# A change to a kernel

A Trainium2 kernel in raw Bass. Each change is traced through the code before it is run; then its result is given, and at the end why.

## The inputs

From the reference program:

~~~python
kernel_name = 'mk_flamingo_gated_d2_seqx_r4_d79ab9'
~~~

The reference program's inputs, by name, type and shape:

~~~text
x: float32 [16, 256, 256]
ctx_1024: float32 [16, 77, 256]
mask_Bx1xSxS2_if1: int32 [16, 1, 256, 77]
mask_1x1xSxS2_ik0: int32 [1, 1, 256, 77]
g_xattn: float32 [2]
g_ffn: float32 [2]
L0_xattn_Wq: float32 [256, 256]
L0_xattn_Wk: float32 [256, 256]
L0_xattn_Wv: float32 [256, 256]
L0_xattn_Wo: float32 [256, 256]
L0_xattn_bo: float32 [256]
L0_ffn_gate_w: float32 [8, 256]
L0_ffn_gate_up_w: float32 [8, 2048, 256]
L0_ffn_down_w: float32 [8, 256, 1024]
L1_xattn_wq_w: float32 [256, 256]
L1_xattn_wq_b: float32 [256]
L1_xattn_wk_w: float32 [256, 256]
L1_xattn_wk_b: float32 [256]
L1_xattn_wv_w: float32 [256, 256]
L1_xattn_wv_b: float32 [256]
L1_xattn_wo_w: float32 [256, 256]
L1_xattn_wo_b: float32 [256]
L1_ffn_w_freq_real: float32 [256, 256]
L1_ffn_w_freq_imag: float32 [256, 256]
L1_ffn_bias: float32 [256]
~~~

## The kernel

This version passes the check below. Parts that the changes do not touch are left out, as marked.

~~~python
from contextlib import ExitStack
import numpy as np
import concourse.bass as bass
from concourse import mybir
F32 = mybir.dt.float32
F16 = mybir.dt.float16
BF16 = mybir.dt.bfloat16
I32 = mybir.dt.int32
U32 = mybir.dt.uint32
ALU = mybir.AluOpType
ACT = mybir.ActivationFunctionType
AX = mybir.AxisListType.X
P = 128
NB, S, D = 16, 256, 256
S2 = 77
H, DH = 16, 16
KC = D // P
QT = S // P
HC = H // KC
E, F = 8, 1024
FC = F // P
TILES = 2 * NB + E
CAP = NB * S + S
SCALE = 64.0
INV = 1.0 / SCALE
BIG = 2.0 ** 100
EPS = 1e-5
ROOT = 0.25
# ... lines 29 to 34 left out
C_ID, C_UT, C_ONE, C_SEL, C_IOTA, C_BASE, C_MH = 0, 128, 256, 384, 392, 400, 408
C_END = C_MH + H * S2
# ... lines 37 to 42 left out
        self.layer, self._half = layer, half
# ... lines 44 to 46 left out
def at(layer, i):
    return Batch(layer, i, i // 2, i % 2)
# ... lines 49 to 60 left out
class Chain:
    def __init__(self, eng, sem, per, i, wait=None):
        self.eng, self.sem, self.per, self.i, self.k = eng, sem, per, i, 0
        self.wait = wait or type(eng).wait_ge
    def link(self, ins):
        self.k += 1
        assert self.k <= self.per, self.sem
        ins.then_inc(self.sem, 1)
        self.wait(self.eng, self.sem, self.i * self.per + self.k)
    def end(self):
        assert self.k == self.per, (self.k, self.per)
def build(nc, a, out):
# ... lines 73 to 76 left out
    x1_d = nc.dram_tensor("x1_scratch", (NB * S, D), F32, kind="Internal").ap()
    xs_d = nc.dram_tensor("expert_in", (E * CAP, D), F32, kind="Internal").ap()
    ys_d = nc.dram_tensor("expert_out", (TILES * S, D), F32, kind="Internal").ap()
    def rows(dram, start):
        return dram[bass.ds(start, S), :].rearrange("(p t) d -> p t d", t=QT)
# ... lines 82 to 84 left out
    with ExitStack() as ctx:
        def sb(name, shape, dt):
            return ctx.enter_context(nc.sbuf_tensor(name, shape, dt))
        def sem(name):
            return ctx.enter_context(nc.semaphore(name))
# ... lines 90 to 93 left out
        cst = sb("cst", [P, C_END], F32)
# ... lines 95 to 104 left out
        we_flat = sb("we", [P, 2, 3 * 2 * 2048], F16)
        we = we_flat[:].rearrange("p b (k i n) -> p b k i n", k=3, i=2)
# ... lines 107 to 178 left out
        shift = sb("shift", [P, E], F32)
        slotx = sb("slotx", [P, NB * QT * 2], F32)
        slott = sb("slott", [P, NB * QT * 2], F32)
        slotz = sb("slotz", [P, NB * QT * 2], F32)
        tbl = sb("tbl", [1, 2 * E + 1], I32)
        zeros = sb("zeros", [P, QT, D], F32)
        wes = sb("wes", [P, 1, 2048], F32)
# ... lines 186 to 209 left out
        s.root = sem("root")
# ... lines 211 to 229 left out
        s.maxima = sem("maxima")
# ... lines 231 to 233 left out
        s.weights = sem("weights")
# ... lines 235 to 274 left out
        s.root_after_step = sem("root_after_step")
        s.combine_step = sem("combine_step")
        s.places_recalled = sem("places_recalled")
        s.padding_zeroed = sem("padding_zeroed")
        s.tiles_counted = sem("tiles_counted")
# ... lines 280 to 285 stand in the diff
        s.tile_high = sem("tile_high")
        s.tile_low = sem("tile_low")
        s.gate_up = sem("gate_up")
        s.gelu = sem("gelu")
        s.product = sem("product")
# ... lines 291 to 295 left out
        s.count_step = sem("count_step")
        used = []
        def wait_apart(eng, which, value):
            eng.wait_ge(which, value)
            if not isinstance(value, int):
# ... lines 301 to 304 left out
                else:
                    eng.tensor_tensor(cell[0:1, n:n + 1], cell[0:1, 1:2], cell[0:1, 1:2], ALU.add)
# ... lines 307 to 317 left out
        def weights_low(eng, b, g):
            if eng is nc.gpsimd:
                wait_apart(eng, s.weights, b.n * GP + g + 1)
            else:
                eng.wait_ge(s.weights, b.n * GP + g + 1)
            eng.tensor_tensor(pr[0:S2, g % 4, 1], pr32[0:S2, g % 2], pr[0:S2, g % 4, 0],
                              ALU.subtract).then_inc(low_done(b, g)[0], 1)
        block = ctx.enter_context(nc.Block())
        @block.sync
        def _(sp):
            def load(b):
                src = (x_d, x1_d)[b.layer]
                sp.dma_start(xin[:, b.par], rows(src, b.i * S)).then_inc(s_xin[b.par], 16)
                msk = rows(m0_d, b.i * S) if b.layer == 0 else rows(m1_d, 0)
                sp.dma_start(mraw[:, b.par], msk).then_inc(s_xin[b.par], 16)
            load(at(0, 0))
            sp.dma_start(cst[:], a["consts"]).then_inc(s.consts_in, 16)
# ... lines 335 to 353 left out
            def step0(b, front, tail, pre, ld):
# ... lines 355 to 358 left out
            def keep(b):
                sp.wait_ge(s.row_update, b.n + 1)
                sp.dma_start(rows(x1_d, b.i * S), x1[:, b.par]).then_inc(s_x1st[b.par], 16)
            free_and_load(at(0, 2))
            sp.wait_ge(s.pool_setup, 8)
            for k in range(5):
                n = TILES * S // P // 5
                dst = ys_d.rearrange("(k p t) d -> k p t d", k=5, p=P)[k]
                sp.dma_start(dst, zeros[:, 0:1].to_broadcast([P, n, D])).then_inc(s.table_zeroed, 16)
            steps(sp, 0, step0)
            keep(at(0, 15))
            for k in range(2):
                sp.wait_ge(s_x1st[k], 16 * (NB // 2))
            sp.wait_ge(s.tiles_counted, 1)
            for k in range(2):
                sp.wait_ge(s_scat[k], 64 * (NB // 2))
            sp.wait_ge(s.padding_zeroed, 16 * E)
            with sp.Fori(0, E) as e:
                t0 = sp.value_load(tbl[0:1, bass.ds(e, 1)], min_val=0, max_val=TILES)
                t1 = sp.value_load(tbl[0:1, bass.ds(e + 1, 1)], min_val=1, max_val=TILES)
                with sp.Fori(t0, t1) as g:
                    sp.wait_ge(s.tile_turned, g + 1)
                    row = tile_row(e, g, t0)
                    sp.dma_start(xs, rows(xs_d, row)).then_inc(s.tile_in, 16)
            tend = sp.value_load(tbl[0:1, E:E + 1], min_val=1, max_val=TILES)
            sp.wait_ge(s.tile_turned, tend + 1)
            sp.dma_start(xs, rows(xs_d, 0)).then_inc(s.tile_in, 16)
            def step1(b, front, tail, pre, ld):
# ... lines 387 to 390 left out
            def store(b):
                sp.wait_ge(s.final_rows, b.i + 1)
                sp.dma_start(rows(out_d, b.i * S), ob[:, b.par]).then_inc(s_ost[b.par], 16)
            for i in range(3):
                free_and_load(at(1, i))
            steps(sp, 1, step1)
            store(at(1, 15))
            for k in range(2):
                sp.wait_ge(s_ost[k], 16 * (NB // 2))
# ... lines 400 to 406 stand in the diff
                pool.tensor_tensor(we[:, par, part, 1], stage, we[:, par, part, 0],
                                   ALU.subtract).then_inc(s.expert_weights, 1)
            def fetch(expert, part):
                if part < 2:
                    src = a["guT"][bass.ds(expert * D + part * P, P), :]
                else:
                    src = a["dnT"][bass.ds(expert * F, F), :].rearrange("(c p) n -> p c n", p=P)
                dst = wes[:, 0] if part < 2 else wes[:, 0].rearrange("p (c n) -> p c n", c=FC)
                pool.dma_start(dst, src).then_inc(s.expert_weights_in, 16)
            def ln_root(kind, count, done, b):
                ch = Chain(pool, (s.root_step, s.root_after_step)[kind], 1, b.n)
                wait_apart(pool, done, b.n + 1)
                ch.link(pool.tensor_scalar(ve[:, kind], mv[:, kind, :, 1], EPS, 1.0, ALU.add, ALU.mult))
                pool.tensor_tensor(rstd[:, kind], ve[:, kind], mhalf[:], ALU.pow).then_inc(count, 1)
            def base(b):
# ... lines 422 to 424 left out
                if not (isinstance(b.n, int) and b.n < 2):
                    pool.wait_ge(s.row_update, b.n - 1)
                pool.tensor_tensor(xb[:, b.par], xin[:, b.par],
                                   bias[:, b.layer].unsqueeze(1).to_broadcast([P, QT, D]),
                                   ALU.add).then_inc(s.residual_base, 1)
# ... lines 430 to 432 left out
            def root(b):
                ln_root(0, s.root, s.variance, b)
            def kdiag(b, k):
                if k == 0:
                    wait_apart(pool, s.keys_out, b.n + 1)
                    if not (isinstance(b.n, int) and b.n < 1):
                        wait_apart(pool, s.keys_diagonal, 2 * b.n)
                    pool.tensor_copy(kp[:, 0], kf[:]).then_inc(s.keys_split, 1)
                else:
                    pool.wait_ge(s.keys_split, 2 * b.n + 1)
                    pool.tensor_tensor(kp[:, 1], kf[:], kp[:, 0], ALU.subtract).then_inc(s.keys_split, 1)
                pool.wait_ge(s.keys_split, 2 * b.n + (k + 1))
                if k == 0 and not (isinstance(b.n, int) and b.n < 2):
                    pool.wait_ge(s.scores, GP * (b.n - 1))
                for c in range(KC):
                    ins = pool.tensor_tensor(
                        kbd[:, b.par, k, c],
                        kp[:, k, c].unsqueeze(1).to_broadcast([P, HC, S2]),
                        cst[:, C_SEL:C_SEL + HC].unsqueeze(2).to_broadcast([P, HC, S2]), ALU.mult)
                ins.then_inc(s.keys_diagonal, 1)
            def scatter(b, t):
                if t == 0:
                    wait_apart(pool, s.placed, b.i + 1)
                for k in range(2):
                    pool.indirect_dma_start(
                        out=xs_d, out_offset=bass.IndirectOffsetOnAxis(
                            ap=slot[:, b.par, 2 * t + k:2 * t + k + 1], axis=0),
                        in_=h2[:, b.par, t], in_offset=None).then_inc(s_scat[b.par], 16)
            def gather(b):
                wait_apart(pool, s.places_recalled, b.i + 1)
                for t in range(QT):
                    for k in range(2):
                        pool.indirect_dma_start(
                            out=yg[:, b.par, t, k], out_offset=None, in_=ys_d,
                            in_offset=bass.IndirectOffsetOnAxis(
                                ap=slot[:, b.par, 2 * t + k:2 * t + k + 1], axis=0)).then_inc(s_gat[b.par], 16)
            def residual3(b):
                pool.wait_ge(s.row_update, b.n + 1)
                if not (isinstance(b.i, int) and b.i < 2):
                    pool.wait_ge(s.final_rows, b.i - 1)
                pool.tensor_tensor(x3b[:, b.par], x1[:, b.par],
                                   bias[:, 2].unsqueeze(1).to_broadcast([P, QT, D]),
                                   ALU.add).then_inc(s.final_base, 1)
            def step(b, front, tail, pre, ld):
# ... lines 477 to 482 stand in the diff
                if ld and b.layer == 1:
                    gather(b.after(3))
                if tail:
                    ln_root(1, s.root_after, s.variance_after, pv)
                if tail and b.layer == 1:
                    residual3(pv)
                if late:
                    scatter(b.after(-2), 1)
                if pre:
                    root(b.after(2))
                w_low(b, 5)
                w_low(b, 6)
# ... lines 495 to 506 stand in the diff
            pool.memset(bm[:], 0.0).then_inc(s.pool_setup, 1)
            pool.memset(nfT[:], 0.0).then_inc(s.pool_setup, 1)
            pool.memset(bqz[:], 0.0).then_inc(s.pool_setup, 1)
            pool.memset(vaug[:, :, 0], 1.0).then_inc(s.pool_setup, 1)
            pool.memset(vaug[:, :, 1], 0.0).then_inc(s.pool_setup, 1)
            pool.wait_ge(s.pool_setup, 8)
            pool.wait_ge(s.consts_in, 16)
            pool.wait_ge(s.dve_setup, 3)
            root(at(0, 0))
            kdiag(at(0, 0), 0)
            kdiag(at(0, 0), 1)
# ... lines 518 to 534 stand in the diff
                    pool.wait_ge(s.expert_weights, chunk)
                    if not first and part == 0:
                        gone = pool.value_load(tbl[0:1, bass.ds(e - 1, 1)], min_val=1, max_val=TILES)
                        pool.wait_ge(s.down, gone * FC + FC)
                    fetch(e, part)
                    wait_apart(pool, s.expert_weights_in, (chunk + 1) * 16)
                    weights(chunk, part, par)
            expert(1, 1, True)
            with pool.Fori(1, E // 2) as pair:
                expert(pair * 2, 0)
                expert(pair * 2 + 1, 1)
# ... lines 546 to 554 stand in the diff
            root(at(1, 1))
            steps(pool, 1, step)
            ln_root(1, s.root_after, s.variance_after, at(1, 15))
            residual3(at(1, 15))
        @block.scalar
        def _(act):
            def h_hi(b):
                act.wait_ge(s.normed_turned, b.n + 1)
                act.activation(hT[:, 0], b_t[:].rearrange("p (c n) -> p c n", c=KC),
                               ACT.Copy).then_inc(s.normed_high, 1)
            def h_norm(b):
                act.wait_ge(s.query_scale, b.n + 1)
                if not (isinstance(b.n, int) and b.n < 1):
                    act.wait_ge(s.normed_turned, b.n)
                for t in range(QT):
                    ins = act.activation(h[:, t], xin[:, b.par, t], ACT.Identity,
                                         bias=nq[:, t:t + 1], scale=rq[:, t:t + 1])
                ins.then_inc(s.normed, 1)
            def h2_norm(b):
                act.wait_ge(s.after_shift, b.n + 1)
                if b.layer == 0:
                    if not (isinstance(b.i, int) and b.i < 2):
                        act.wait_ge(s_scat[b.par], b.own * 64)
                else:
                    if not (isinstance(b.i, int) and b.i < 2):
                        act.wait_ge(s.normed_after_turned, b.n - 1)
                for t in range(QT):
                    ins = act.activation(h2[:, b.par, t], x1[:, b.par, t], ACT.Identity,
                                         bias=nr[:, t:t + 1], scale=rstd[:, 1, t:t + 1])
                ins.then_inc(s.normed_after, 1)
            def q_hi(b):
                act.wait_ge(s.queries, b.n + 1)
                if not (isinstance(b.n, int) and b.n < 2):
                    act.wait_ge(s.scores, GP * (b.n - 1))
                act.activation(qT[:, b.par, 0], b_proj[:].rearrange("p (c n) -> p c n", c=KC),
                               ACT.Copy, scale=INV).then_inc(s.queries_high, 1)
            def k_out(b):
                act.wait_ge(s.keys_values, b.n + 1)
                if not (isinstance(b.n, int) and b.n < 1):
                    act.wait_ge(s.keys_split, 2 * b.n)
                for c in range(KC):
                    ins = act.activation(kf[:, c], b_small[:, c * S2:(c + 1) * S2], ACT.Identity,
                                         bias=bkq[:, c:c + 1] if b.layer else 0.0, scale=INV)
                ins.then_inc(s.keys_out, 1)
            def m_out(b):
                act.wait_ge(s.mask_turned, b.n + 1)
                act.activation(mrhs[:], b_top[0:MK, 384:512].bitcast(BF16), ACT.Copy).then_inc(s.mask_ready, 1)
            def expo(b, g):
                act.wait_ge(s.scores, b.n * GP + g + 1)
                if not (isinstance(b.n, int) and b.n * GP + g < 2):
                    act.wait_ge(*(low_done(b, g - 2) if g >= 2 else low_done(b.after(-1), g - 2 + GP)))
                if not (isinstance(b.n, int) and b.n * GP + g < 4):
                    act.wait_ge(s.weighted_values, b.n * GP + (g - 3))
                act.activation(pr32[0:S2, g % 2], b_s[g % 2][0:S2, :], ACT.Exp, scale=ROOT)
                act.activation(pr[0:S2, g % 4, 0], b_s[g % 2][0:S2, :], ACT.Exp,
                               scale=ROOT).then_inc(s.weights, 1)
            def v_hi(b):
                act.wait_ge(s.values_out, b.n + 1)
                if not (isinstance(b.n, int) and b.n < 2):
                    act.wait_ge(s.weighted_values, GP * (b.n - 1))
                act.activation(vaug[0:S2, b.par, 0, :, 0:DH], v32[0:S2], ACT.Copy).then_inc(s.values_high, 1)
            def tail_out(b):
                act.wait_ge(s.normed_after_turned, b.n + 1)
                src = b_t[:].rearrange("p (c n) -> p c n", c=KC)
                dst = h2T[:] if b.layer == 0 else h2s[:, 0]
                act.activation(dst, src, ACT.Copy).then_inc(s.normed_after_high, 1)
            def a_hi(b):
# ... lines 622 to 627 stand in the diff
                if tail:
                    a_hi(pv)
                expo(b, 1)
                if front:
                    v_hi(nx)
                expo(b, 2)
                if front:
                    h_hi(nx)
                expo(b, 3)
                expo(b, 4)
                if front:
                    q_hi(nx)
# ... lines 640 to 643 left out
                    tail_out(pv)
                expo(b, 6)
                expo(b, 7)
                if pre:
                    h_norm(b.after(2))
                if front:
# ... lines 650 to 655 stand in the diff
                if k == 0:
                    act.wait_ge(s.attention_weights_in, 16 * NW)
                act.activation(wat[:, k, 0].rearrange("p c n -> p (c n)"), wst[:, k], ACT.Copy,
                               scale=SCALE).then_inc(s.act_setup, 1)
            act.wait_ge(s.context_in, 16)
            act.activation(ctxs[:, 0], ctx32, ACT.Copy).then_inc(s.act_setup, 1)
            act.wait_ge(s.pool_setup, 6)
            act.activation(bqz[0:1, 0], bqrow[0:1, :], ACT.Copy, scale=SCALE).then_inc(s.act_setup, 1)
            for k in range(2):
                act.wait_ge(s.fourier_product, k + 1)
                act.activation(afT[:, k], b_f[k][:].rearrange("p (c n) -> p c n", c=KC),
                               ACT.Copy).then_inc(s.fourier_read, 1)
            act.wait_ge(s.fourier_product, 3)
            act.activation(mf[:, 0], b_f[2][:].rearrange("p (c n) -> p c n", c=KC), ACT.Copy,
                           scale=SCALE / D).then_inc(s.fourier_read, 1)
            h_norm(at(0, 0))
            h_hi(at(0, 0))
            k_out(at(0, 0))
            v_hi(at(0, 0))
            q_hi(at(0, 0))
            k_out(at(0, 1))
            h_norm(at(0, 1))
            m_out(at(0, 0))
            steps(act, 0, step)
# ... lines 680 to 688 stand in the diff
                               ACT.Copy).then_inc(s.tile_high, 1)
            act.wait_ge(s.credits_given, 1)
            act.wait_ge(s.table_zeroed, 16 * 5)
            x_hi(0)
            with act.Fori(0, E) as e:
                t0 = act.value_load(tbl[0:1, bass.ds(e, 1)], min_val=0, max_val=TILES)
                t1 = act.value_load(tbl[0:1, bass.ds(e + 1, 1)], min_val=1, max_val=TILES)
                with act.Fori(t0, t1) as g:
                    for fc in range(FC):
                        act.wait_ge(s.gate_up, g * FC + (fc + 1))
                        act.wait_ge(s.product, g * FC + (fc + 7))
                        act.activation(ge[:, fc % 2], bank[1 + fc % 3][:, 0:S], ACT.Gelu,
                                       scale=INV).then_inc(s.gelu, 1)
                    x_hi(g + 1)
                    act.wait_ge(s.down, g * FC + 2 * FC)
                    act.wait_ge(s.expert_rows_stored, g * 16 + 16)
                    for t in range(QT):
                        act.activation(ysb[:, t], bank[4 + t][:, 0:D], ACT.Copy,
                                       scale=INV).then_inc(s.expert_rows, 1)
                    act.wait_ge(s.expert_rows, g * 2 + 4)
                    act.dma_start(rows(ys_d, g * S), ysb).then_inc(s.expert_rows_stored, 16)
            h_norm(at(1, 0))
            h_hi(at(1, 0))
            act.wait_ge(s.unmasked_turned, 1)
            act.activation(nfT[0:1, :], b_top[0:1, 384:512].bitcast(BF16), ACT.Copy).then_inc(s.unmasked_ready, 1)
            k_out(at(1, 0))
            v_hi(at(1, 0))
            q_hi(at(1, 0))
            k_out(at(1, 1))
            h_norm(at(1, 1))
            m_out(at(1, 0))
            steps(act, 1, step)
            a_hi(at(1, 15))
            h2_norm(at(1, 15))
            tail_out(at(1, 15))
        @block.vector
        def _(dve):
            def stats(kind, src, sem_done, b, par):
                ch = Chain(dve, (s.stats_step, s.stats_after_step)[kind], 1, b.n, wait_apart)
                dve.bn_stats(st[:, kind, 0], src[:, par, 0])
                ch.link(dve.bn_stats(st[:, kind, 1], src[:, par, 1]))
                dve.bn_aggr(mv[:, kind, 0], st[:, kind, 0])
                dve.bn_aggr(mv[:, kind, 1], st[:, kind, 1]).then_inc(sem_done, 1)
            def pre_stats(b):
                dve.wait_ge(s_xin[b.par], 32 * (b.half + 1))
                if b.layer == 1:
                    dve.wait_ge(s_gat[b.par], b.own * 64 + 64)
                    dve.tensor_copy(wcur[:, b.par], wtok[:, bass.ds(b.i, 1)].rearrange(
                        "p o t k -> p (o t k)")).then_inc(s.combine_step, 1)
                    dve.wait_ge(s.combine_step, b.i * 3 + 1)
                    for k in range(2):
                        for t in range(QT):
                            ins = dve.scalar_tensor_tensor(
                                xin[:, b.par, t], yg[:, b.par, t, k],
                                wcur[:, b.par, 2 * t + k:2 * t + k + 1], xin[:, b.par, t],
                                ALU.mult, ALU.add)
# ... lines 745 to 747 left out
                if b.layer == 1:
                    dve.tensor_copy(zeros[:, 0, 0:1], wcur[:, b.par, 0:1]).then_inc(s.experts_added, 1)
            def mask_flags(b):
                ch = Chain(dve, s.mask_step, 3, b.n)
                ch.link(dve.tensor_scalar(eqf[:], mraw[:, b.par], 0, None, ALU.is_equal))
                ch.link(dve.tensor_reduce(full[:], eqf[:], AX, ALU.min))
                dve.tensor_scalar(nbig[:], full[:], BIG, -BIG, ALU.mult, ALU.add)
                ch.link(dve.tensor_scalar(nf[:], full[:], -1.0, 1.0, ALU.mult, ALU.add))
            def mask_rows(b, first=False):
                if not first:
                    dve.wait_ge(s.mask_turned, b.n)
                dve.tensor_tensor(bm[:, :, 0:S2], eqf[:],
                                  nbig[:].unsqueeze(2).to_broadcast([P, QT, S2]), ALU.mult)
            def pre_norm(b, first=False):
                ch = Chain(dve, s.norm_step, 1, b.n)
                dve.wait_ge(s.root, b.n + 1)
                if not first:
                    dve.wait_ge(s.normed, b.n)
                ch.link(dve.tensor_tensor(rq[:], rstd[:, 0], nf[:], ALU.mult))
                dve.scalar_tensor_tensor(nq[:], mv[:, 0, :, 0], -1.0, rq[:],
                                         ALU.mult, ALU.mult).then_inc(s.query_scale, 1)
            def low(dst, hi, src, done, hi_done, n, scale):
                dve.wait_ge(hi_done, n + 1)
                dve.scalar_tensor_tensor(dst, src[:].rearrange("p (c n) -> p c n", c=KC), scale, hi,
                                         ALU.mult, ALU.subtract).then_inc(done, 1)
            def v_out(b):
                dve.wait_ge(s.keys_out, b.n + 1)
                if not (isinstance(b.n, int) and b.n < 1):
                    dve.wait_ge(s.values_low, b.n)
                dst = v32[0:S2]
                src = b_small[0:S2, 160:416].rearrange("p (h d) -> p h d", h=H)
                if b.layer == 0:
                    dve.tensor_scalar(dst, src, INV, None, ALU.mult).then_inc(s.values_out, 1)
                else:
                    dve.scalar_tensor_tensor(dst, src, INV,
                                             bias[0:S2, 3].rearrange("p (h d) -> p h d", h=H),
                                             ALU.mult, ALU.add).then_inc(s.values_out, 1)
            def v_low(b):
                dve.wait_ge(s.values_high, b.n + 1)
                dve.tensor_tensor(vaug[0:S2, b.par, 1, :, 0:DH], v32[0:S2], vaug[0:S2, b.par, 0, :, 0:DH],
                                  ALU.subtract).then_inc(s.values_low, 1)
# ... lines 789 to 791 left out
            def maxima(b, g):
                dve.wait_ge(s.top_scores, b.n * GP + g + 1)
                t, q = g // 4, g % 4
                dve.tensor_reduce(bm[:, t, MROW + 4 * q:MROW + 4 * q + 4],
                                  a_place(g).rearrange("p (h k) -> p h k", h=4),
                                  AX, ALU.max).then_inc(s.maxima, 1)
            def normalise(b):
                dve.wait_ge(s.weighted_values, GP * (b.n + 1))
                if not (isinstance(b.n, int) and b.n < 1):
                    dve.wait_ge(s.attended_turned, b.n)
                ch = Chain(dve, s.attended_step, 1, b.n)
# ... lines 803 to 805 left out
                for t in range(QT):
                    ins = dve.tensor_tensor(att[:, t].rearrange("p (h d) -> p h d", h=H), o[t][:, :, 0:DH],
                                            rden[:, t].unsqueeze(2).to_broadcast([P, H, DH]), ALU.mult)
                ins.then_inc(s.attended, 1)
            def residual(b):
# ... lines 811 to 815 left out
                elif not (isinstance(b.i, int) and b.i < 2):
                    dve.wait_ge(s.final_base, b.i - 1)
                gate = tgs[:, b.layer:b.layer + 1]
                dve.scalar_tensor_tensor(x1[:, b.par], b_proj[:].rearrange("p (t n) -> p t n", t=QT), gate,
                                         xb[:, b.par], ALU.mult, ALU.add).then_inc(s.row_update, 1)
                dve.wait_ge(s.row_update, b.n + 1)
                stats(1, x1, s.variance_after, b, b.par)
            def renorm(b):
                dve.wait_ge(s.root_after, b.n + 1)
                dve.scalar_tensor_tensor(nr[:], mv[:, 1, :, 0], -1.0, rstd[:, 1],
                                         ALU.mult, ALU.mult).then_inc(s.after_shift, 1)
            def route(b):
                ch = Chain(dve, s.route_step, 5, b.i, wait_apart)
                dve.wait_ge(s.logits, b.i + 1)
                ch.link(dve.tensor_copy(lg[:], b_proj[:, 0:QT * E].rearrange("p (t e) -> p t e", t=QT)))
                dve.max(top[:, 0], lg[:, 0])
                ch.link(dve.max(top[:, 1], lg[:, 1]))
                dve.max_index(topi[:, 0], top[:, 0], lg[:, 0])
                ch.link(dve.max_index(topi[:, 1], top[:, 1], lg[:, 1]))
                dve.tensor_tensor(gap[:, bass.ds(b.i, 1)].rearrange("p o t -> p (o t)"),
                                  top[:, :, 1], top[:, :, 0], ALU.subtract)
                ch.link(dve.tensor_copy(topf[:], topi[:]))
                for k in range(2):
                    ins = dve.tensor_tensor(oh[:, :, k],
                                            cst[:, C_IOTA:C_IOTA + E].unsqueeze(1).to_broadcast([P, QT, E]),
                                            topf[:, :, k:k + 1].to_broadcast([P, QT, E]), ALU.is_equal)
                ch.link(ins)
                dve.tensor_tensor(pick[:], oh[:, :, 0], oh[:, :, 1], ALU.add).then_inc(s.picked, 1)
                ch.end()
            def place(b):
                ch = Chain(dve, s.place_step, 4, b.i)
                dve.wait_ge(s.prefix, b.i + 1)
                ch.link(dve.tensor_tensor(rank[:], b_proj[:, 16:32].rearrange("p (t e) -> p t e", t=QT),
                                          carry[:].unsqueeze(1).to_broadcast([P, QT, E]), ALU.add))
                dve.tensor_tensor(carry[:], carry[:], b_proj[:, 32:40], ALU.add)
                for k in range(2):
                    ins = dve.tensor_tensor(sel2[:, :, k], oh[:, :, k], rank[:], ALU.mult)
                ch.link(ins)
                ch.link(dve.tensor_reduce(slotf[:], sel2[:], AX, ALU.add))
                if not (isinstance(b.i, int) and b.i < 2):
                    dve.wait_ge(s_scat[b.par], b.own * 64)
                ch.link(dve.tensor_copy(slot[:, b.par], slotf[:].rearrange("p t k -> p (t k)")))
                dve.tensor_copy(slots[:, bass.ds(b.i, 1)].rearrange("p o k -> p (o k)"),
                                slot[:, b.par]).then_inc(s.placed, 1)
                ch.end()
            def recall(b):
                if not (isinstance(b.i, int) and b.i < 2):
                    dve.wait_ge(s_gat[b.par], b.own * 64)
                dve.tensor_copy(slot[:, b.par],
                                slots[:, bass.ds(b.i, 1)].rearrange("p o k -> p (o k)")).then_inc(s.places_recalled, 1)
            def finish(b):
                dve.wait_ge(s.fourier_out, b.i + 1)
                dve.wait_ge(s.final_base, b.i + 1)
                if not (isinstance(b.i, int) and b.i < 2):
                    dve.wait_ge(s_ost[b.par], b.own * 16)
                dve.scalar_tensor_tensor(ob[:, b.par], b_proj[:].rearrange("p (t n) -> p t n", t=QT),
                                         tgs[:, 3:4], x3b[:, b.par], ALU.mult, ALU.add).then_inc(s.final_rows, 1)
# ... lines 873 to 880 left out
            def step(b, front, tail, pre, ld):
                nx, pv = b.after(1), b.after(-1)
# ... lines 883 to 888 left out
                if front:
                    v_low(nx)
                w_low(b, 2)
                if front:
                    front_low(nx)
                if tail:
                    residual(pv)
                w_low(b, 3)
                w_low(b, 4)
                if tail:
# ... lines 899 to 909 stand in the diff
                if pre and b.layer == 0:
                    mask_flags(b.after(2))
                if front:
                    maxima(nx, 2)
                    maxima(nx, 3)
# ... lines 915 to 920 left out
                if front:
                    maxima(nx, 4)
                    maxima(nx, 5)
                if pre:
                    pre_norm(b.after(2))
                if front:
                    maxima(nx, 6)
                w_low(b, 7)
                if front:
                    maxima(nx, 7)
                normalise(b)
                if tail and b.layer == 0:
                    place(pv)
                if pre:
# ... lines 935 to 940 stand in the diff
            dve.tensor_copy(oneb[:], cst[:, C_ONE:C_ONE + P])
            dve.tensor_copy(carry[:], cst[:, C_BASE:C_BASE + E])
            dve.tensor_copy(mhead[:], cst[0:MK, C_MH:C_END].rearrange("p (h k) -> p h k", h=H)).then_inc(s.consts_in, 1)
            dve.wait_ge(s.act_setup, 1)
            dve.tensor_scalar(tgs[:], tg[:], INV, None, ALU.mult)
            for k, g in ((0, 0), (1, 1), (2, 3)):
                dve.tensor_scalar(bias[:, k], bias[:, k], tg[:, g:g + 1], None, ALU.mult).then_inc(s.dve_setup, 1)
            for k in range(NW):
                dve.wait_ge(s.act_setup, k + 2)
                dve.scalar_tensor_tensor(wat[:, k, 1].rearrange("p c n -> p (c n)"), wst[:, k], SCALE,
                                         wat[:, k, 0].rearrange("p c n -> p (c n)"),
                                         ALU.mult, ALU.subtract).then_inc(s.dve_setup, 1)
            dve.wait_ge(s.act_setup, NW + 2)
            dve.tensor_tensor(ctxs[:, 1], ctx32, ctxs[:, 0], ALU.subtract).then_inc(s.dve_setup, 1)
            dve.wait_ge(s.act_setup, NW + 3)
            dve.scalar_tensor_tensor(bqz[0:1, 1], bqrow[0:1, :], SCALE, bqz[0:1, 0],
                                     ALU.mult, ALU.subtract).then_inc(s.dve_setup, 1)
            dve.wait_ge(s.fourier_read, 3)
            dve.scalar_tensor_tensor(mf[:, 1], b_f[2][:].rearrange("p (c n) -> p c n", c=KC), SCALE / D,
                                     mf[:, 0], ALU.mult, ALU.subtract).then_inc(s.dve_setup, 1)
# ... lines 961 to 971 left out
            for g in range(GP):
                maxima(at(0, 0), g)
            mask_flags(at(0, 1))
            pre_norm(at(0, 1))
            mask_rows(at(0, 1))
            steps(dve, 0, step)
            a_low(at(0, 15))
            residual(at(0, 15))
# ... lines 980 to 986 stand in the diff
            ch.link(dve.tensor_scalar(ntf[:], nti2[:], 1.0, None, ALU.max))
            ch.link(dve.memset(tsf[:], 0.0))
            ch.link(dve.memset(eqf[:, 0, 0:E], 1.0))
            ch.link(dve.tensor_tensor_scan(tsf[:, 1:E + 1], eqf[:, 0, 0:E], ntf[:], 0.0,
                                           ALU.mult, ALU.add))
            ch.link(dve.tensor_copy(tbl[0:1, 0:E + 1], tsf[0:1]))
# ... lines 993 to 1003 stand in the diff
            dve.wait_ge(s.gap_exponential, 2)
            ch.link(dve.tensor_scalar(wone[:], wexp[:], 1.0, None, ALU.add))
            ch.link(dve.reciprocal(wone[:], wone[:]))
            ch.link(dve.tensor_scalar(wtok[:, :, :, 0], wone[:], tg[:, 2:3], None, ALU.mult))
            dve.tensor_tensor(wtok[:, :, :, 1], wtok[:, :, :, 0], wexp[:], ALU.mult).then_inc(s.token_weights, 1)
# ... lines 1009 to 1014 left out
            def x_low(g):
                dve.wait_ge(s.tile_high, g + 1)
                dve.tensor_tensor(xT[:, 1], b_t[:].rearrange("p (c n) -> p c n", c=KC), xT[:, 0],
                                  ALU.subtract).then_inc(s.tile_low, 1)
            dve.wait_ge(s.tiles_counted, 1)
            x_low(0)
            with dve.Fori(0, E) as e:
                t0 = dve.value_load(tbl[0:1, bass.ds(e, 1)], min_val=0, max_val=TILES)
                t1 = dve.value_load(tbl[0:1, bass.ds(e + 1, 1)], min_val=1, max_val=TILES)
                with dve.Fori(t0, t1) as g:
                    for fc in range(FC):
                        dve.wait_ge(s.gelu, g * FC + (fc + 1))
                        dve.scalar_tensor_tensor(a32[:, fc % 2], bank[1 + fc % 3][:, S:2 * S], INV,
                                                 ge[:, fc % 2], ALU.mult, ALU.mult).then_inc(s.product, 1)
                        dve.wait_ge(s.product, g * FC + (fc + 9))
                        dve.wait_ge(s.down, g * FC + (fc + 5))
                        dve.tensor_copy(act16[:, fc % 4, 0], a32[:, fc % 2]).then_inc(s.activation, 1)
                        dve.wait_ge(s.activation, g * (2 * FC) + (2 * fc + 1))
                        dve.tensor_tensor(act16[:, fc % 4, 1], a32[:, fc % 2], act16[:, fc % 4, 0],
                                          ALU.subtract).then_inc(s.activation, 1)
# ... lines 1035 to 1051 left out
            for g in range(GP):
                maxima(at(1, 0), g)
# ... lines 1054 to 1061 left out
        def _(pe):
            def turn(dst, src):
                for c in range(KC):
                    for t in range(QT):
                        last = pe.transpose(dst[:, c * S + t * P:c * S + (t + 1) * P],
                                            src[:, t, c * P:(c + 1) * P], ident)
# ... lines 1068 to 1074 left out
            def proj_q(b):
                pe.wait_ge(s.normed_low, b.n + 1)
                for m in range(KC):
                    n = 0
                    total = 6 + (2 if b.layer else 0)
                    if b.layer:
                        for k in range(2):
                            pe.matmul(b_proj[:, m * S:(m + 1) * S], bqz[:, k, m * P:(m + 1) * P], nfT[:],
# ... lines 1083 to 1091 left out
            def proj_kv(b):
                for m in range(KC):
                    for n, (c, i, j) in enumerate([(c, i, j) for c in range(KC) for i, j in PASSES]):
                        pe.matmul(b_small[:, m * S2:(m + 1) * S2],
                                  wat[:, 4 * b.layer + 1, i, c, m * P:(m + 1) * P],
                                  ctxs[:, j, c, bass.ds(b.i * S2, S2)], start=n == 0, stop=n == 5)
                for n, (c, i, j) in enumerate([(c, i, j) for c in range(KC) for i, j in PASSES]):
                    last = pe.matmul(b_small[0:S2, 160:416], ctxs[:, i, c, bass.ds(b.i * S2, S2)],
                                     wat[:, 4 * b.layer + 2, j, c], start=n == 0, stop=n == 5)
                last.then_inc(s.keys_values, 1)
            def top_scores(b, g):
# ... lines 1103 to 1109 left out
                elif g == 1:
                    pe.wait_ge(s.values_out, b.n + (2 if isinstance(b.i, int) and b.i == 0 else 1))
                else:
                    pe.wait_ge(s.maxima, b.n * GP + (g - 1))
# ... lines 1114 to 1117 left out
            def t_mask(b):
                pe.wait_ge(s.maxima, GP * (b.n + 1))
# ... lines 1120 to 1123 left out
            def scores(b, g):
# ... lines 1125 to 1128 left out
                if g >= 2:
                    pe.wait_ge(s.weights, b.n * GP + (g - 1))
# ... lines 1131 to 1177 left out
            def step(b, front, tail, pre, ld):
                nx, pv = b.after(1), b.after(-1)
# ... lines 1180 to 1206 left out
                if tail:
                    if front:
                        pe.wait_ge(s.normed_low, nx.n + 1)
# ... lines 1210 to 1215 left out
                if tail:
                    pe.wait_ge(s.normed_after_high, pv.n + 1)
                    if front:
                        pe.wait_ge(s.queries_low, nx.n + 1)
# ... lines 1220 to 1224 left out
                if front:
                    top_scores(nx, 4)
                    top_scores(nx, 5)
                scores(b, 7)
                values(b, 5)
                if front:
                    top_scores(nx, 6)
                values(b, 6)
                if front:
                    top_scores(nx, 7)
# ... lines 1235 to 1237 left out
                if front:
                    t_mask(nx)
                if pre:
                    pe.wait_ge(s.maxima, GP * (nx.n + 1))
                    proj_kv(b.after(2))
# ... lines 1243 to 1259 left out
            proj_kv(b0)
            proj_q(b0)
            pe.wait_ge(s.values_out, 1)
            proj_kv(at(0, 1))
# ... lines 1264 to 1269 left out
            pe.wait_ge(s.placed, NB - 1)
            proj_o(last0)
            t_h2(last0)
            pe.wait_ge(s.normed_after_high, NB)
            logits(last0)
            prefix(last0)
            pe.wait_ge(s.tiles_counted, 1)
            pe.wait_ge(s.credits_given, 1)
            def t_x(g):
                pe.wait_ge(s.tile_in, g * 16 + 16)
                turn(b_t, xs).then_inc(s.tile_turned, 1)
            gate_up = we
            def up(par, g, fc):
                pe.wait_ge(s.product, g * FC + ((fc + 6) if fc >= 3 else (7, 8, 6)[fc]))
                for half in range(2):
                    col = half * F + fc * P
                    for n, (c, i, j) in enumerate([(c, i, j) for c in range(KC) for i, j in PASSES]):
                        last = pe.matmul(bank[1 + fc % 3][:, half * S:(half + 1) * S],
# ... lines 1288 to 1290 left out
            def down(par, g, fc):
                if fc == 0:
                    pe.wait_ge(s.expert_rows, g * 2 + 2)
                pe.wait_ge(s.activation, g * (2 * FC) + (2 * fc + 2))
                for t in range(QT):
                    for n, (i, j) in enumerate(PASSES):
                        last = pe.matmul(bank[4 + t][:, 0:D], act16[:, fc % 4, i, t * P:(t + 1) * P],
                                         we[:, par, 2, j, fc * D:(fc + 1) * D],
                                         start=fc == 0 and n == 0, stop=fc == FC - 1 and n == 2)
                last.then_inc(s.down, 1)
            t_x(0)
            with pe.Fori(0, E // 2) as pair:
                for par in range(2):
                    e = pair * 2 + par
                    t0 = pe.value_load(tbl[0:1, bass.ds(e, 1)], min_val=0, max_val=TILES)
                    t1 = pe.value_load(tbl[0:1, bass.ds(e + 1, 1)], min_val=1, max_val=TILES)
                    with pe.Fori(t0, t1) as g:
                        pe.wait_ge(s.expert_weights, e * 3 + 3)
                        pe.wait_ge(s.tile_low, g + 1)
                        up(par, g, 0)
# ... lines 1311 to 1321 stand in the diff
                last = pe.transpose(b_top[0:1, 384 + 64 * t:384 + 64 * (t + 1)].bitcast(BF16),
# ... lines 1323 to 1329 stand in the diff
            for g in range(GP):
                top_scores(b1, g)
            t_mask(b1)
            steps(pe, 1, step)
            last1 = at(1, 15)
            t_att(last1)
            pe.wait_ge(s.final_rows, NB - 1)
            proj_o(last1)
            t_h2(last1)
            pe.wait_ge(s.normed_after_low, NB)
            token_major(h2s, mf, s.fourier_out)
def tables():
    c = np.zeros((P, C_END), np.float32)
# ... lines 1343 to 1348 left out
    c[:, C_BASE:C_BASE + E] = np.arange(E) * CAP
    m = np.zeros((P, H, S2), np.float32)
# ... lines 1351 to 1357 left out
def kernel(**inputs):
# ... lines 1359 to 1362 left out
    laid = {
        "x": arr["x"], "mask0": arr["mask_Bx1xSxS2_if1"], "mask1": arr["mask_1x1xSxS2_ik0"],
        "consts": consts, "dcos": dcos, "dsin": dsin, "dnsin": tables()[2] * np.float32(-1),
        "ctxT": arr["ctx_1024"].transpose(2, 0, 1).reshape(D, NB * S2),
# ... lines 1367 to 1385 left out
    out = nc.dram_tensor("out_0", (NB, S, D), F32, kind="ExternalOutput").ap()
# ... lines 1387 to 1389 left out
~~~

## The check

Each version is built for the chip and then run in the instruction-level simulator with its race detector on. The run must end, and the outputs must be finite and agree with the reference within bounds. A version can fail by a data race, a semaphore race, a deadlock, NaN or inf, wrong values, a read of memory that it has not written, or a refusal by the build. The simulator fills memory that was never written with NaN and refuses most reads of bytes that still belong to an earlier tile.

## Change 1, to the kernel above

~~~diff
--- before.py
+++ after.py
@@ -280,6 +280,7 @@
         s.gap_exponential = sem("gap_exponential")
         s.expert_weights_in = sem("expert_weights_in")
         s.expert_weights = sem("expert_weights")
+        s.first_high = sem("first_high")
         s.split_step = sem("split_step")
         s.tile_turned = sem("tile_turned")
         s.tile_in = sem("tile_in")
@@ -400,7 +401,7 @@
         @block.gpsimd
         def _(pool):
             def weights(chunk, part, par, waited=None):
-                ch = Chain(pool, s.split_step, 2, chunk, wait_apart)
+                ch = Chain(pool, s.split_step, 2, chunk - 3, wait_apart)
                 stage = wes[:, 0]
                 ch.link(pool.tensor_scalar(stage, stage, SCALE, 1.0, ALU.mult, ALU.mult))
                 ch.link(pool.tensor_copy(we[:, par, part, 0], stage))
@@ -477,6 +478,9 @@
                 pv = b.after(-1)
                 if front:
                     kdiag(b.after(1), 0)
+                if b.layer == 0 and isinstance(b.i, int) and b.i in (14, 15):
+                    pool.wait_ge(s.expert_weights, b.i - 13)
+                    fetch(0, b.i - 13)
                 late = b.layer == 0 and not (isinstance(b.i, int) and b.i < 2)
                 if late:
                     scatter(b.after(-2), 0)
@@ -495,12 +499,6 @@
                 if front:
                     kdiag(b.after(1), 1)
                     base(b.after(1))
-                if b.layer == 0 and isinstance(b.i, int) and b.i in (13, 14):
-                    part = b.i - 12
-                    pool.wait_ge(s.expert_weights, part)
-                    fetch(0, part)
-                    pool.wait_ge(s.expert_weights_in, 16 * (part + 1))
-                    weights(part, part, 0)
             pool.memset(cell[0:1, 1:2], 0.0).then_inc(s.pool_setup, 1)
             pool.memset(mhalf[:], -0.5).then_inc(s.pool_setup, 1)
             pool.memset(zeros[:], 0.0).then_inc(s.pool_setup, 1)
@@ -518,17 +516,11 @@
             base(at(0, 0))
             root(at(0, 1))
             fetch(0, 0)
-            pool.wait_ge(s.expert_weights_in, 16)
-            weights(0, 0, 0)
             steps(pool, 0, step)
             ln_root(1, s.root_after, s.variance_after, at(0, 15))
             for i in (14, 15):
                 for t in range(QT):
                     scatter(at(0, i), t)
-            pool.wait_ge(s.tiles_counted, 1)
-            with pool.Fori(0, E) as e:
-                end = pool.value_load(tbl[0:1, bass.ds(e + (E + 1), 1)], min_val=0, max_val=E * CAP - S)
-                pool.dma_start(rows(xs_d, end), zeros[:]).then_inc(s.padding_zeroed, 16)
             def expert(e, par, first=False):
                 for part in range(3):
                     chunk = e * 3 + part
@@ -546,9 +538,9 @@
             tend = pool.value_load(tbl[0:1, E:E + 1], min_val=1, max_val=TILES)
             wait_apart(pool, s.expert_rows_stored, (tend + 1) * 16)
             gather(at(1, 0))
+            kdiag(at(1, 0), 0)
+            root(at(1, 0))
             gather(at(1, 1))
-            root(at(1, 0))
-            kdiag(at(1, 0), 0)
             kdiag(at(1, 0), 1)
             base(at(1, 0))
             gather(at(1, 2))
@@ -622,6 +614,9 @@
                 act.wait_ge(s.attended_turned, b.n + 1)
                 act.activation(aT[:, 0], b_t[:].rearrange("p (c n) -> p c n", c=KC),
                                ACT.Copy).then_inc(s.attended_high, 1)
+            def first_expert(part):
+                act.wait_ge(s.expert_weights_in, 16 * (part + 1))
+                act.activation(we[:, 0, part, 0], wes[:, 0], ACT.Copy, scale=SCALE).then_inc(s.first_high, 1)
             def step(b, front, tail, pre, ld):
                 nx, pv = b.after(1), b.after(-1)
                 expo(b, 0)
@@ -650,6 +645,8 @@
                     m_out(nx)
                 if pre:
                     k_out(b.after(2))
+                if b.layer == 0 and isinstance(b.i, int) and b.i >= 13:
+                    first_expert(b.i - 13)
             act.wait_ge(s.small_inputs_in, 16 * 8)
             act.activation(tg[:], gates[:], ACT.Tanh).then_inc(s.act_setup, 1)
             for k in range(NW):
@@ -680,9 +677,12 @@
             a_hi(at(0, 15))
             h2_norm(at(0, 15))
             tail_out(at(0, 15))
+            act.wait_ge(s.tiles_counted, 1)
+            with act.Fori(0, E) as e:
+                end = act.value_load(tbl[0:1, bass.ds(e + (E + 1), 1)], min_val=0, max_val=E * CAP - S)
+                act.dma_start(rows(xs_d, end), zeros[:]).then_inc(s.padding_zeroed, 16)
             act.wait_ge(s.gap_exponential, 1)
             act.activation(wexp[:], gap[:], ACT.Exp).then_inc(s.gap_exponential, 1)
-            act.wait_ge(s.tiles_counted, 1)
             def x_hi(g):
                 act.wait_ge(s.tile_turned, g + 2)
                 act.activation(xT[:, 0], b_t[:].rearrange("p (c n) -> p c n", c=KC),
@@ -899,11 +899,11 @@
                     renorm(pv)
                 if front:
                     q_low(nx)
+                if front:
+                    maxima(nx, 0)
+                    maxima(nx, 1)
                 if pre:
                     pre_stats(b.after(2))
-                if front:
-                    maxima(nx, 0)
-                    maxima(nx, 1)
                 w_low(b, 5)
                 if tail and b.layer == 1:
                     h2_low(pv)
@@ -935,6 +935,11 @@
                     if b.layer == 0:
                         mask_rows(b.after(2))
                     v_out(b.after(2))
+                if b.layer == 0 and isinstance(b.i, int) and b.i >= 13:
+                    part = b.i - 13
+                    dve.wait_ge(s.first_high, part + 1)
+                    dve.scalar_tensor_tensor(we[:, 0, part, 1], wes[:, 0], SCALE, we[:, 0, part, 0],
+                                             ALU.mult, ALU.subtract).then_inc(s.expert_weights, 1)
             dve.wait_ge(s.consts_in, 16)
             dve.tensor_copy(identb[:], ident)
             dve.tensor_copy(utb[:], cst[:, C_UT:C_UT + P])
@@ -980,7 +985,7 @@
             renorm(at(0, 15))
             route(at(0, 15))
             place(at(0, 15))
-            ch = Chain(dve, s.count_step, 13 + 2 * E, 0)
+            ch = Chain(dve, s.count_step, 19, 0)
             ch.link(dve.tensor_tensor(ntf[:], carry[:], cst[:, C_BASE:C_BASE + E], ALU.subtract))
             ch.link(dve.tensor_scalar(nti[:], ntf[:], float(S - 1), None, ALU.add))
             ch.link(dve.tensor_scalar(nti2[:], nti[:], 8, None, ALU.logical_shift_right))
@@ -993,11 +998,15 @@
             dve.tensor_copy(tbl[0:1, E + 1:2 * E + 1], carry[0:1, :]).then_inc(s.tiles_counted, 1)
             ch.link(dve.tensor_scalar(shift[:], ntf[:], float(S), -float(CAP), ALU.mult, ALU.add))
             ch.link(dve.tensor_copy(slotx[:], slots[:].rearrange("p b k -> p (b k)")))
-            for e in range(1, E):
-                src = slotx if e == 1 else slotz
-                ch.link(dve.tensor_scalar(slott[:], slotx[:], float(e * CAP), shift[:, e - 1:e],
-                                          ALU.is_ge, ALU.mult))
-                ch.link(dve.tensor_tensor(slotz[:], src[:], slott[:], ALU.add))
+            n = NB * QT * 2
+            past = h[:].rearrange("p t n -> p (t n)")[:, 0:n * (E - 1)].rearrange("p (n e) -> p n e", n=n)
+            ch.link(dve.tensor_tensor(past, slotx[:].unsqueeze(2).to_broadcast([P, n, E - 1]),
+                                      cst[:, C_BASE + 1:C_BASE + E].unsqueeze(1).to_broadcast([P, n, E - 1]),
+                                      ALU.is_ge))
+            ch.link(dve.tensor_tensor(past, past, shift[:, 0:E - 1].unsqueeze(1).to_broadcast([P, n, E - 1]),
+                                      ALU.mult))
+            ch.link(dve.tensor_reduce(slott[:], past, AX, ALU.add))
+            ch.link(dve.tensor_tensor(slotz[:], slotx[:], slott[:], ALU.add))
             ch.link(dve.tensor_copy(slots[:].rearrange("p b k -> p (b k)"), slotz[:]))
             ch.link(dve.memset(wone[:], 0.0))
             dve.tensor_copy(wone[:, 0, 0:1], gap[:, 0, 0:1]).then_inc(s.gap_exponential, 1)
@@ -1311,11 +1320,13 @@
                         up(par, g, 1)
                         for fc in range(2, FC):
                             up(par, g, fc)
+                            if fc == 2:
+                                t_x(g + 1)
                             down(par, g, fc - 2)
-                        t_x(g + 1)
                         down(par, g, FC - 2)
                         down(par, g, FC - 1)
             b1 = at(1, 0)
+            proj_kv(b1)
             t_h(b1)
             pe.wait_ge(s.unmasked_ready, 1)
             for t in range(QT):
@@ -1323,7 +1334,6 @@
                                     nfb[:, t:t + 1], identb[:])
             last.then_inc(s.unmasked_turned, 1)
             pe.wait_ge(s.unmasked_ready, 2)
-            proj_kv(b1)
             proj_q(b1)
             pe.wait_ge(s.values_out, NB + 1)
             proj_kv(at(1, 1))
~~~

### Trace

1. The hunks in order:
 - New semaphore `first_high`.
 - Pool `weights` counts `split_step` from `chunk - 3`.
 - Pool `step` in layer 0 fetches parts 1 and 2 of expert 0 into `wes` at i = 14, 15. The old block at 13, 14 and its `weights` calls go.
 - The initial `weights(0, 0, 0)` goes.
 - The padding DMAs leave Pool together with `pool.wait_ge(s.tiles_counted, 1)`.
 - Pool's layer 1 opening puts `kdiag(at(1, 0), 0)` and `root(at(1, 0))` after the first gather.
 - ACT gains `first_expert`, called at the end of steps 13 to 15, and the padding DMAs.
 - DVE moves two `maxima` ahead of `pre_stats`, and writes the low half of expert 0.
 - `count_step` becomes 19, with a widened slot shift held in `h`.
 - PE moves `t_x(g + 1)` to fc == 2 and `proj_kv(b1)` ahead of `t_h(b1)`.

2. Expert 0 weights: does each `wes` reuse wait for its readers?
 - `fetch(0, 0)` brings `expert_weights_in` to 16. ACT at the end of step 13 waits for 16, writes the high half and sets `first_high` to 1. DVE waits for 1, writes the low half and sets `expert_weights` to 1.
 - Pool at step 14 waits for 1 and fetches part 1 (32). ACT at step 14 waits for 32.
 - Pool at step 15 waits for 2 and fetches part 2 (48).
 - `expert(1, 1, True)` starts at chunk 3 and waits for `expert_weights` >= 3, which DVE gives at the end of step 15.
 - Both slices are [P, 2048], and the value `64*w - hi` matches the old split. The reuse closes.

3. Can the step 14 wait form a cycle?
 - DVE ends step 13 after `v_out(15)`, which needs `keys_out` 16. ACT's `k_out(15)` waits for `keys_split` >= 30, and Pool's `kdiag(14, 1)` in step 13 supplies that.
 - `pre_norm(15)` needs `root(15)`, issued in Pool step 13.
 - Neither needs anything behind the new wait, so there is no cycle here.

4. `split_step`: the first Pool chunk is 3, so its waits are 0*2+1 and 0*2+2. Chunk 4 waits for 3 and 4. The count agrees.

5. Padding on ACT:
 - `tbl` is read after `tiles_counted` >= 1.
 - `zeros` was Pool's third setup increment, and ACT has already waited for `pool_setup` >= 6.
 - Row ranges start at the final `carry` and run S rows. Scatters stay below it, and CAP = 4096 + 256 leaves the room.
 - SP still waits for `padding_zeroed` 128 and for both `s_scat`. DVE touches `zeros` again only in layer 1. This closes.

6. Which Pool access relied on the removed `tiles_counted` wait?
 - `expert(2, 0)` runs `pool.value_load(tbl[0:1, bass.ds(e - 1, 1)], ...)`.
 - Before it come `placed` 16 (through `scatter(15)`), then `expert_weights` 3 from DVE, then Pool's own chunk increments. DVE writes `tbl` after `place(15)`.
 - None of those waits follows the `tbl` write, so this read is unordered. Three fetches of 1 MiB and their splits stand before it, so the write has most likely landed by then. It counts as a possible race, depending on whether a register load is tracked.

7. `count_step`:
 - The old total was 13 + 16 = 29, with 14 links from the loop, so 15 others. The new block has 4 links, and 15 + 4 = 19.
 - `past` takes 64*7 = 448 elements of the 512 per partition in `h`.
 - Slot x >= e*CAP for e = 1..7 uses C_BASE+1 to C_BASE+7, paired with `shift` 0 to 6, as the old loop did.
 - `h` is rewritten by `h_norm(at(1, 0))` only after `query_scale` 17, which comes from DVE. This closes.

8. PE's `t_x(g + 1)` at fc == 2:
 - `b_t` was last read by `x_low(g)`, and PE waits for `tile_low` g + 1 before `up(par, g, 0)`.
 - ACT writes `xT` for g + 1 only after all eight gelus, so after the `gate_up` matmuls that read it.
 - SP loads xs once `tile_turned` reaches g + 1. The early transpose is ordered.

9. `proj_kv(b1)` before `t_h(b1)`: its bank is `b_small`. Whether that bank is `bank[4 + t]`, which ACT may still be reading for the last tile, depends on left-out lines.

10. DVE's `maxima(nx, 0)` and `(nx, 1)` before `pre_stats`: they wait only for `top_scores`. No printed source of those scores depends on the statistics of b + 2, which would come later.

11. Pool's layer 1 opening, with b = at(1, 0) and b.n = 16: can `kdiag` run before `root`?
 - `kdiag` with k = 0 does `wait_apart(pool, s.keys_out, b.n + 1)`, so it needs 17.
 - Only `k_out` increments `keys_out`. Layer 0 gives 16: `k_out` of 0 and 1 in the prologue, then 2 to 15 from `pre` steps. The 17th is the explicit `k_out(at(1, 0))`.
 - On ACT that call stands after `h_norm(at(1, 0))` and `h_hi(at(1, 0))`, an order the diff leaves alone. The Trainium skill's PSUM page calls ScalarE's queue strict FIFO, so `k_out` cannot overtake them.
 - `h_norm` waits for `s.query_scale` >= 17. That increment belongs to `pre_norm(at(1, 0))`, which does `dve.wait_ge(s.root, b.n + 1)`, also 17.
 - `root` 17 comes from `root(at(1, 0))` on Pool, which now stands behind the blocked `kdiag`.

12. Could another increment break the ring?
 - `root` is raised only by `ln_root(0, s.root, ...)`: layer 0 supplies 0, 1 and then 2 to 15, so 16.
 - Although PE's `proj_kv(b1)` now comes early and supplies `keys_values` 17, ACT is held earlier, at `h_norm`.
 - The ring is Pool `keys_out` 17 → ACT `query_scale` 17 → DVE `root` 17 → Pool.

13. Forecast: the ring of step 11 stops every schedule once the expert phase ends. The unordered `tbl` read of step 6 comes earlier but rests on how such a load is tracked, and the bank question of step 9 is open. The certain fault is the hang, so the run is expected to end in deadlock at the start of layer 1.

Verdict before the run: it deadlocks (chance of passing: 2 in 100).

### Result

The version failed with a data race.

~~~text
RaceCondition: Single-core race (core 0)
READ(tbl) without proper synchronization with prior op WRITE(tbl) which is DVE instruction #1013, but this READ is only synchronized with DVE instructions through #1005.
Prior Instruction I-3989 : DVE TensorCopy wait:S[count_step]>=7 out=[dt.int32@tbl_set:[[17, 1], [1, 9]]] in=[dt.float32@tsf_set:[[9, 1], [1, 9]]]  update:S[count_step]++1
Current Instruction I-791 :  PL TensorLoad out=[R[Pool_tmp_load_tbl_784]] in=[dt.int32@tbl_set:R[Pool_tmp_789][[17, 1], [1, 1]], dt.int32@tbl_set:R[Pool_tpb_base_hi][[17, 1], [1, 1]]] 
~~~

## Trying a fix

Step 6: Pool load I-791 of `tbl` is ordered only through DVE #1005; I-3989, DVE #1013, writes the nine counts later. One `tiles_counted` wait after `expert(1, 1, True)` covers every later Pool load. Step 11's hidden ring needs `root` ahead of `kdiag`.

~~~diff
--- before.py
+++ after.py
@@ -533,4 +533,5 @@
                     weights(chunk, part, par)
             expert(1, 1, True)
+            pool.wait_ge(s.tiles_counted, 1)
             with pool.Fori(1, E // 2) as pair:
                 expert(pair * 2, 0)
@@ -539,7 +540,7 @@
             wait_apart(pool, s.expert_rows_stored, (tend + 1) * 16)
             gather(at(1, 0))
-            kdiag(at(1, 0), 0)
             root(at(1, 0))
             gather(at(1, 1))
+            kdiag(at(1, 0), 0)
             kdiag(at(1, 0), 1)
             base(at(1, 0))
~~~

`tiles_counted` rises after both `tbl` writes, so all later Pool loads are ordered, and DVE needs nothing behind the wait. `root(at(1, 0))` needs the statistics of gather 0 only; `kdiag` again follows both gathers, so no hidden order of DVE can hold it on gather 1. The remaining risk is step 9: `proj_kv(b1)` may share a bank with ACT's last `ysb` copy. The padding DMAs on ACT's queue are a smaller one. Chance of passing: 70 in 100.

The patched version passed the check.

The patched version passed; it was not run on a chip. The wait cures the unordered read with one edge before the Pool loop's loads, and expert 1's fetches may still precede it. `root` ahead of `kdiag` breaks the traced ring, but neither hunk was run alone. `root` keeps its place before the second gather; `kdiag` gives up its own. Placing `kdiag` directly after `root` would keep more, if left-out DVE lines allow it. That `root(at(1, 0))` needs only the first gather also rests on left-out DVE lines; the passed run shows that this order did not hang.

## Why change 1 failed

The check's race detector asks that a read be ordered after the write of the same bytes. Before the change, Pool's wait for the padding loop also protected the expert loads. Without it, Pool's furthest wait on DVE is `placed` 16, which precedes the `tbl` copy.

Nothing orders the pair on a chip either. Three 1 MiB fetches make a stale value improbable; no run shows one. If stale, `gone` gives a wrong `down` threshold.

The trace in hindsight. Step 6 reached the exact pair, then discounted it: "the write has most likely landed by then. It counts as a possible race". Elapsed time orders nothing, and the check stated that a race detector runs. The missing edge was certain from the printed waits.

Step 13 put the hang above it as "the certain fault", although it noted that the `tbl` read "comes earlier". The load stands in the expert phase, before `kdiag(at(1, 0), 0)`, so Pool meets it first on every schedule.

The ring of step 11 holds in the printed code, but the failing run stopped before it. The patched version lacks it, because `root(at(1, 0))` again precedes `kdiag(at(1, 0), 0)`. The failing version with only the wait restored was not run, so no run shows the hang itself. The bank question of step 9 raised no failure in the patched version's run.

To carry over. When a block moves to another engine, list the waits that leave with it and check every later access on the old engine that they ordered, register loads such as `value_load` included. A missing edge that the race detector meets before a hang decides the result, however long the work in between.
